# A change to a kernel

A Trainium2 kernel in raw Bass. Each change is traced through the code before it is run; then its result is given, and at the end why.

## The inputs

From the reference program:

~~~python
kernel_name = 'mk_gnn_resnorm_d1_gnn_r8_a45830'
_drawn_inputs = setup_inputs
def setup_inputs(seed: int=0):
    np.random.seed(seed)
    _w = jnp.asarray
    def _rec_inputs():
        import jax
        import jax.numpy as jnp
        _gk = jax.random.key(seed)
        x = -0.000202 + 1 * jax.random.normal(jax.random.fold_in(_gk, 1), (6250, 128), jnp.float32)
        src = jax.random.randint(jax.random.fold_in(_gk, 2), (200000,), 0, 6250, jnp.int32)
        dst = jax.random.randint(jax.random.fold_in(_gk, 3), (200000,), 0, 6250, jnp.int32)
        _o = jnp.argsort(dst, stable=True)
        src = src[_o]
        dst = dst[_o]
        edge_type_3 = jax.random.randint(jax.random.fold_in(_gk, 12), (200000,), 0, 3, jnp.int32)
        return (x, src, dst, edge_type_3)
    x, src, dst, edge_type_3 = _rec_inputs()
    def _L0_gnn_setup():
        import jax, jax.numpy as jnp
        import numpy as np
        N_NODES = 6250
        N_EDGES = 37500
        INPUT_DIM = 128
        HIDDEN_DIM = 256
        NUM_HEADS = 8
        HEAD_DIM = HIDDEN_DIM // NUM_HEADS
        NUM_EDGE_TYPES = 3
        key = jax.random.key(seed)
        ks = jax.random.split(key, 12)
        s_in = 1.0 / np.sqrt(INPUT_DIM)
        s_hid = 1.0 / np.sqrt(HIDDEN_DIM)
        return {'node_features': jax.random.normal(ks[0], (N_NODES, INPUT_DIM), jnp.float32), 'edges': jax.random.randint(ks[1], (N_EDGES, 2), 0, N_NODES), 'edge_types': jax.random.randint(ks[2], (N_EDGES,), 0, NUM_EDGE_TYPES), 'Wq': jax.random.normal(ks[3], (HIDDEN_DIM, INPUT_DIM), jnp.float32) * s_in, 'bq': jax.random.normal(ks[4], (HIDDEN_DIM,), jnp.float32) * s_in, 'Wk': jax.random.normal(ks[5], (HIDDEN_DIM, INPUT_DIM), jnp.float32) * s_in, 'bk': jax.random.normal(ks[6], (HIDDEN_DIM,), jnp.float32) * s_in, 'Wv': jax.random.normal(ks[7], (HIDDEN_DIM, INPUT_DIM), jnp.float32) * s_in, 'bv': jax.random.normal(ks[8], (HIDDEN_DIM,), jnp.float32) * s_in, 'edge_emb': jax.random.normal(ks[9], (NUM_EDGE_TYPES, HIDDEN_DIM), jnp.float32), 'Wo': jax.random.normal(ks[10], (INPUT_DIM, HIDDEN_DIM), jnp.float32) * s_hid, 'bo': jax.random.normal(ks[11], (INPUT_DIM,), jnp.float32) * s_hid}
    _L0_gnn_all = _L0_gnn_setup()
    _L0_gnn_in = {k: v for k, v in _L0_gnn_all.items() if k in ('Wq', 'bq', 'Wk', 'bk', 'Wv', 'bv', 'edge_emb', 'Wo', 'bo')}
    del _L0_gnn_all
    return {'x': x, 'src': src, 'dst': dst, 'edge_type_3': edge_type_3, 'L0_gnn_Wq': _L0_gnn_in['Wq'], 'L0_gnn_bq': _L0_gnn_in['bq'], 'L0_gnn_Wk': _L0_gnn_in['Wk'], 'L0_gnn_bk': _L0_gnn_in['bk'], 'L0_gnn_Wv': _L0_gnn_in['Wv'], 'L0_gnn_bv': _L0_gnn_in['bv'], 'L0_gnn_edge_emb': _L0_gnn_in['edge_emb'], 'L0_gnn_Wo': _L0_gnn_in['Wo'], 'L0_gnn_bo': _L0_gnn_in['bo']}
def setup_inputs(seed=0):
    import zlib
    import numpy as np
    out = dict(_drawn_inputs(seed))
    spreads = {}
    factors = {'L0_gnn_bq': 5.462, 'L0_gnn_bk': 5.102}
    for name, (base, spread) in spreads.items():
        noise = np.random.default_rng([zlib.crc32(name.encode()), seed]).standard_normal(out[name].shape)
        drawn = base * np.exp(spread * noise) if base else spread * noise
        out[name] = jnp.asarray(drawn.astype(out[name].dtype))
    for name, factor in factors.items():
        out[name] = (out[name] * factor).astype(out[name].dtype)
    return out
~~~

## The kernel

This version passes the check below. Parts that the changes do not touch are left out, as marked.

~~~python
import numpy as np
import concourse.bass as bass
from concourse import mybir
from contextlib import ExitStack
FP32 = mybir.dt.float32
BF16 = mybir.dt.bfloat16
I32 = mybir.dt.int32
U32 = mybir.dt.uint32
ALU = mybir.AluOpType
ACT = mybir.ActivationFunctionType
AX = mybir.AxisListType
P = 128
N = 6250
E = 200000
D = 128
HD = 256
H = 8
DH = HD // H
KINDS = 3
NT = -(-N // P)
TAIL = N - (NT - 1) * P
EPS = 1e-5
SCALE = 1.0 / float(np.sqrt(np.float32(DH)))
GT = 8
GROUPS = 2 * (-(-E // (2 * GT * P)))
ET = GROUPS * GT
EFULL = E // P
HI = NT + 1
PADKEY = NT * P + P - 1
KCOLS = KINDS * NT
SLOTS = 8
BLOCKS = (E + (SLOTS - 1) * N) // SLOTS
NS = -(-BLOCKS // P)
# ... lines 34 to 39 stand in the diff
    with ExitStack() as ctx:
        def sb(name, shape, dt=FP32, c=ctx):
            return c.enter_context(nc.sbuf_tensor(name, shape, dt))
        def sem(name):
            return ctx.enter_context(nc.semaphore(name))
        q_tab = nc.dram_tensor("q_tab", [NT * P, HD], FP32).ap()
        kv_tab = nc.dram_tensor("kv_tab", [NT * P, 2 * HD], FP32).ap()
        key_rows = nc.dram_tensor("key_rows", [ET, P], I32).ap()
        rec = nc.dram_tensor("rec", [NS * SUP, 2], I32).ap()
        sums = nc.dram_tensor("sums", [TROWS, HD], FP32).ap()
# ... lines 50 to 52 left out
        iota_row_i = sb("iota_row_i", [P, KCOLS], I32)
        iota_row = sb("iota_row", [P, KCOLS], BF16)
        part_i = sb("part_i", [P, 1], I32)
        part_f = sb("part_f", [P, 1])
        blk_i = sb("blk_i", [P, 1], I32)
        blk_f = sb("blk_f", [P, 1])
        own = sb("own", [P, BPT])
        trash = sb("trash", [P, 1])
        wot = sb("wot", [P, 2, D])
        perm = sb("perm", [P, P])
        kindw = sb("kindw", [P, KINDS, D])
        key_c = sb("key_c", [P, ET])
        dst_c = sb("dst_c", [P, ET])
        lo_c = sb("lo_c", [P, ET])
        hi_c = sb("hi_c", [P, ET])
# ... lines 68 to 74 stand in the diff
            wl = sb("wl", [P, 6, D], FP32, c0)
            wt = sb("wt", [P, 6 * P], FP32, c0)
            bias = sb("bias", [P, 3, HD], FP32, c0)
            wol = sb("wol", [P, HD], FP32, c0)
            bob = sb("bob", [P, D], FP32, c0)
            embt = sb("embt", [P, KINDS, 2], FP32, c0)
            xin = sb("xin", [P, 2, D], FP32, c0)
# ... lines 82 to 88 stand in the diff
            HALF = 3 * HD // 2
            weights_in, emb_in, bias_in = sem("weights_in"), sem("emb_in"), sem("bias_in")
            consts, wt_done, wo_done, wo_copied = sem("consts"), sem("wt_done"), sem("wo_done"), sem("wo_copied")
            wt_copied, kindw_done, pads_set = sem("wt_copied"), sem("kindw_done"), sem("pads_set")
            x_in = [sem("x_in0"), sem("x_in1")]
            x_turned, xt_copied, qkv_done, qkv_biased = sem("x_turned"), sem("xt_copied"), sem("qkv_done"), sem("qkv_biased")
            qkv_out = [sem("qkv_out0"), sem("qkv_out1")]
            inits_out, fill_set = sem("inits_out"), sem("fill_set")
            block = c0.enter_context(nc.Block())
            @block.sync
            def _(sp):
# ... lines 100 to 102 left out
                for i, b in enumerate((bq, bk, bv)):
                    sp.dma_start(bias[:, i, :], b.unsqueeze(0).to_broadcast([P, HD])).then_inc(bias_in, 16)
                sp.dma_start(bob[:, :], bo.unsqueeze(0).to_broadcast([P, D])).then_inc(bias_in, 16)
                def load_x(t, par, rows):
                    sp.dma_start(xin[0:rows, par, :], x[bass.ds(t * P, rows), :]).then_inc(x_in[par], 16)
                def store_qkv(t, par):
                    sp.wait_ge(qkv_biased, t + 1)
                    sp.sem_inc(pass_sp, 1)
                    sp.dma_start(q_tab[bass.ds(t * P, P), :], qkv[:, par, 0:HD]).then_inc(qkv_out[par], 16)
                    sp.dma_start(kv_tab[bass.ds(t * P, P), :], qkv[:, par, HD:]).then_inc(qkv_out[par], 16)
# ... lines 113 to 115 left out
                with sp.Fori(0, NT // 2 - 1) as i:
# ... lines 117 to 126 left out
            def _(gp):
                gp.memset(ident[:, :], 0.0).then_inc(pads_gp := sem("pads_gp"), 1)
                gp.memset(below[:, :], 1.0).then_inc(pads_gp, 1)
                gp.memset(above[:, :], 1.0).then_inc(pads_gp, 1)
                gp.iota(part_i[:, :], pattern=[[0, 1]], base=0, channel_multiplier=1).then_inc(consts, 1)
                gp.iota(iota_row_i[:, :], pattern=[[1, KCOLS]], base=0, channel_multiplier=0).then_inc(consts, 1)
                gp.wait_ge(pads_gp, 3)
                gp.affine_select(out=ident[:, :], in_=ident[:, :], compare_op=ALU.not_equal, fill=1.0,
                                 base=0, pattern=[[-1, P]], channel_multiplier=1).then_inc(consts, 1)
                gp.affine_select(out=below[:, :], in_=below[:, :], compare_op=ALU.is_gt, fill=0.0,
                                 base=0, pattern=[[-1, P]], channel_multiplier=1).then_inc(consts, 1)
                gp.affine_select(out=above[:, :], in_=above[:, :], compare_op=ALU.is_gt, fill=0.0,
                                 base=0, pattern=[[1, P]], channel_multiplier=-1).then_inc(consts, 1)
                with nc.allow_non_contiguous_dma(reason="768 elements, once"):
                    for k in range(KINDS):
                        gp.dma_start(embt[:, k, :], emb[k, :].rearrange("(c p) -> p c", p=P)).then_inc(emb_in, 16)
# ... lines 143 to 149 stand in the diff
                              zero[:, :].unsqueeze(1).to_broadcast([P, nfull, HD])).then_inc(inits_out, 16)
                act.dma_start(sums[nfull * P:TROWS, :], zero[0:TROWS - nfull * P, :]).then_inc(inits_out, 16)
                def copy_xt(t, par):
                    act.wait_ge(x_turned, t + 1)
                    act.activation(xt[:, par, :], px[:, par, 0:P], ACT.Copy).then_inc(xt_copied, 1)
                with act.Fori(0, NT // 2) as i:
                    for par in range(2):
                        copy_xt(2 * i + par, par)
                copy_xt(NT - 1, 0)
                act.wait_ge(inits_out, 48)
            @block.tensor
            def _(pe):
                pe.wait_ge(consts, 5)
                pe.wait_ge(weights_in, 64)
                for c in range(6):
                    last = pe.transpose(pw[:, c * P:(c + 1) * P], wl[:, c, :], ident[:, :])
                last.then_inc(wt_done, 1)
                pe.wait_ge(wt_copied, 1)
                for c in range(2):
                    last = pe.transpose(pw[:, c * P:(c + 1) * P], wol[:, c * P:(c + 1) * P], ident[:, :])
                last.then_inc(wo_done, 1)
                pe.wait_ge(wo_copied, 1)
                pe.wait_ge(emb_in, 16 * KINDS)
                for k in range(KINDS):
                    for c in range(2):
                        last = pe.matmul(pw[:, k * D:(k + 1) * D], embt[:, k, c:c + 1].to_broadcast([P, P]),
                                         wot[:, c, :], start=(c == 0), stop=(c == 1))
                last.then_inc(kindw_done, 1)
                def tile(t, par, early):
                    pe.wait_ge(x_in[par], 16 * (t // 2 + 1) if isinstance(t, int) else 8 * (t - par) + 16)
# ... lines 180 to 183 left out
                    for c in range(2):
                        last = pe.matmul(pq[:, par, c, 0:HALF], xt[:, par, :], wt[:, c * HALF:(c + 1) * HALF],
# ... lines 186 to 194 left out
            def _(dve):
                chain = [0]
                def link(ins):
                    chain[0] += 1
                    ins.then_inc(DCH, 1)
                    dve.wait_ge(DCH, chain[0])
# ... lines 201 to 212 left out
                for i in range(BT):
                    last = dve.tensor_copy(perm[:, 32 * i:32 * i + 32].rearrange("p (b q k) -> p b q k", b=2, q=4),
# ... lines 215 to 236 left out
        with ExitStack() as c1:
# ... lines 238 to 253 left out
            hist = c1.enter_context(nc.psum_tensor("hist", [P, 512], FP32))
            pre = c1.enter_context(nc.psum_tensor("pre", [P, 512], FP32))
            pads1, edges_in, rows_out = sem("pads1"), sem("edges_in"), sem("rows_out")
            raw_f, turned, cols_done = sem("raw_f"), sem("turned"), sem("cols_done")
# ... lines 258 to 271 left out
            def _(pe):
# ... lines 273 to 283 left out
                def count(g, par):
                    pe.wait_ge(onehots, g + 1)
                    for k in range(GT):
                        last = pe.matmul(hist[:, 0:KCOLS], oh_lo[:, par, k, :], oh_kh[:, par, k, :],
# ... lines 288 to 295 left out
            def _(dve):
                chain = [0]
                def link(ins):
                    chain[0] += 1
                    ins.then_inc(DCH, 1)
                    dve.wait_ge(DCH, chain[0])
# ... lines 302 to 328 left out
                def onehot(g, par, first):
# ... lines 330 to 334 left out
                    for k in range(GT):
                        dve.tensor_scalar(oh_lo[:, par, k, :], iota_row[:, 0:P], win[:, par, 0, k:k + 1], None, ALU.is_equal)
                        last = dve.tensor_scalar(oh_kh[:, par, k, :], iota_row[:, :], win[:, par, 1, k:k + 1], None, ALU.is_equal)
# ... lines 338 to 361 left out
        with ExitStack() as c2:
# ... lines 363 to 386 left out
            def _(sp):
                def load(g, par, first):
                    if not first:
                        sp.wait_ge(krow_read, g - 1)
                        sp.sem_inc(pass_sp, 1)
                    sp.dma_start(krow[:, par, :], key_rows[bass.ds(g * GT, GT), :].rearrange("t e -> (t e)")
                                 .unsqueeze(0).to_broadcast([P, GT * P])).then_inc(krow_in[par], 16)
# ... lines 394 to 446 left out
            def _(dve):
                chain = [0]
                def link(ins):
                    chain[0] += 1
                    ins.then_inc(DCH, 1)
                    dve.wait_ge(DCH, chain[0])
                def step(g, par, do_oh, do_sel, gs=None, early=False):
                    q = 1 - par
                    if do_oh:
                        for n, a in enumerate((key_c, dst_c, lo_c, hi_c)):
                            last = dve.tensor_copy(win2[:, par, n, :], a[:, bass.ds(g * GT, GT)])
# ... lines 458 to 460 left out
                    for k in range(GT):
                        if do_oh:
                            dve.tensor_scalar(oh_e[:, par, k, :], iota_row[:, 0:P], win2[:, par, 2, k:k + 1], None, ALU.is_equal)
                            dve.tensor_scalar(oh_h[:, par, k, :], iota_row[:, 0:HI], win2[:, par, 3, k:k + 1], None, ALU.is_equal)
                            last = dve.tensor_scalar(oh_t[:, par, k, :], lrow[:, k * P:(k + 1) * P], part_f[:, 0:1], None, ALU.is_equal)
                            if k == GT - 1:
                                last.then_inc(ohs, 1)
                            last = dve.scalar_tensor_tensor(junk[:, k, :], krow[:, par, k * P:(k + 1) * P], win2[:, par, 0, k:k + 1],
                                                            below[:, :], ALU.is_equal, ALU.mult, accum_out=within[:, par, k:k + 1])
                            if k == GT - 1:
                                last.then_inc(krow_read, 1)
                        if do_sel:
                            dve.wait_ge(looked, gs * GT + k + 1)
                            last = dve.scalar_tensor_tensor(junk_s[:, k, :], iota_row[:, 0:HI], win2[:, q, 3, k:k + 1],
                                                            look[:, k % 4, 0:HI], ALU.is_equal, ALU.mult,
                                                            accum_out=base[:, q, k:k + 1])
                            last.then_inc(selected, 1)
                    if do_sel:
                        dve.wait_ge(selected, gs * GT + GT)
                        link(dve.tensor_tensor(sl[:, :], base[:, q, :], within[:, q, :], ALU.add))
                        if not early:
                            dve.wait_ge(scattered[q], (GT * 16) * (gs // 2) if isinstance(gs, int) else (GT * 8) * (gs - q))
# ... lines 483 to 491 left out
                    dve.sem_clear(DCH)
                    chain[0] = 0
                step(0, 0, True, False)
                step(1, 1, True, True, 0, True)
                step(2, 0, True, True, 1, True)
                step(3, 1, True, True, 2)
                with dve.Fori(2, GROUPS // 2) as i:
                    for par in range(2):
# ... lines 500 to 507 stand in the diff
            qd = sb("qd", [P, 2, TPS, 4, H * BPT], FP32, c3)
            valid = sb("valid", [P, TPS], FP32, c3)
            mask = sb("mask", [P, 2, TPS, BPT], FP32, c3)
            kt = sb("kt", [P, 2, BT * HD], FP32, c3)
            sc = sb("sc", [P, BT * HD], FP32, c3)
            se = sb("se", [P, BT, H, H], FP32, c3)
            ex = sb("ex", [P, BT, H, H], FP32, c3)
            mx = sb("mx", [P, BT, H], FP32, c3)
            den = sb("den", [P, BT, H], FP32, c3)
            rm = sb("rm", [P, BT, H, BPT], FP32, c3)
# ... lines 518 to 645 stand in the diff
                    n = 2 * s + b
                    if b == 0:
                        pe.wait_ge(q_spread, s + 1)
                    pe.wait_ge(k_turned, n + 1)
                    if not isinstance(n, int) or n >= 2:
                        pe.wait_ge(shifted, n - 1)
                    for i in range(BT):
# ... lines 653 to 778 stand in the diff
            sq = kv[:, :, :, :].rearrange("p a b c -> p (a b c)")[:, 0:NT * D].rearrange("p (t d) -> p t d", d=D)
            ms = sb("ms", [P, RING, HD], FP32, c4)
            mst = sb("mst", [P, 2, HD], FP32, c4)
            stat = sb("stat", [P, 3, NT], FP32, c4)
            pt4 = c4.enter_context(nc.psum_tensor("pt4", [P, 2, 512], FP32))
            py4 = c4.enter_context(nc.psum_tensor("py4", [P, 2, 512], FP32))
            x_all, steps, squared, rooted, y_out = sem("x_all"), sem("steps"), sem("squared"), sem("rooted"), sem("y_out")
            centred, cleared, varied = sem("centred"), sem("cleared"), sem("varied")
            ms_in = [sem(f"ms_in{i}") for i in range(RING)]
            ms_turned, mst_copied, out_done, x_added = sem("ms_turned"), sem("mst_copied"), sem("out_done"), sem("x_added")
            block = c4.enter_context(nc.Block())
            @block.sync
            def _(sp):
                def load(t, r):
                    sp.dma_start(ms[:, r, :], sums[bass.ds(t * P, P), :]).then_inc(ms_in[r], 16)
                for r in range(RING):
                    load(r, r)
                sp.wait_ge(cleared, 1)
                sp.dma_start(xs[:, 0:NT - 1, :], x[0:(NT - 1) * P, :].rearrange("(t p) d -> p t d", p=P)).then_inc(x_all, 16)
                sp.dma_start(xs[0:TAIL, NT - 1, :], x[(NT - 1) * P:N, :]).then_inc(x_all, 16)
                with sp.Fori(1, NT // RING) as i:
                    for r in range(RING):
                        sp.wait_ge(ms_turned, RING * i + r - 3)
                        sp.sem_inc(pass_sp, 1)
                        load(RING * i + r, r)
                sp.wait_ge(ms_turned, NT - RING)
                load(NT - 1, 0)
                sp.wait_ge(steps, 1)
                sp.dma_start(out[0:(NT - 1) * P, :].rearrange("(t p) d -> p t d", p=P), xs[:, 0:NT - 1, :]).then_inc(y_out, 16)
                sp.dma_start(out[(NT - 1) * P:N, :], xs[0:TAIL, NT - 1, :]).then_inc(y_out, 16)
                sp.wait_ge(y_out, 32)
            @block.tensor
            def _(pe):
                def tile(t, r, uses_r, first):
                    k = r % 2
                    pe.wait_ge(ms_in[r], 16 * uses_r)
                    for c in range(2):
                        last = pe.transpose(pt4[:, k, c * P:(c + 1) * P], ms[:, r, c * P:(c + 1) * P], ident[:, :])
# ... lines 817 to 820 left out
                    for c in range(2):
                        last = pe.matmul(py4[:, k, 0:D], mst[:, k, c * P:(c + 1) * P], wot[:, c, :], start=(c == 0), stop=(c == 1))
# ... lines 823 to 847 left out
            def _(dve):
                chain = [0]
                def link(ins):
                    chain[0] += 1
                    ins.then_inc(DCH, 1)
                    dve.wait_ge(DCH, chain[0])
# ... lines 854 to 857 left out
                for k in range(KINDS):
                    for t in range(NT):
                        last = dve.scalar_tensor_tensor(xs[:, t, :], kindw[:, k, :], counts[:, k, t:t + 1], xs[:, t, :], ALU.mult, ALU.add)
                    link(last)
                def add(t, k):
# ... lines 863 to 896 left out
~~~

## The check

Each version is built for the chip and then run in the instruction-level simulator with its race detector on. The run must end, and the outputs must be finite and agree with the reference within bounds. A version can fail by a data race, a semaphore race, a deadlock, NaN or inf, wrong values, a read of memory that it has not written, or a refusal by the build. The simulator fills memory that was never written with NaN and refuses most reads of bytes that still belong to an earlier tile. The race detector takes semaphore waits and drains, with what follows from them, as order. Queue order serves between TensorE's matmuls and transposes, except in the row-tile case below; on another engine it does not order a compute instruction's write after an earlier compute instruction's read, whatever the distance. It also counts as data races, when nothing orders them, two engines on one PSUM bank and 32-partition quadrant, reads included; two matmuls from different row tiles of one tiling mode into one bank and quadrant; and two Pool instructions in which different Q7 cores both read or both write the same 16 partitions, the cores being counted from each operand's start partition. A wait on an engine's compute instruction covers its earlier compute instructions. Most reads of SBUF or PSUM bytes last written under another tensor's name are refused, padding included.

## Change 1, to the kernel above

~~~diff
--- before.py
+++ after.py
@@ -34,6 +34,7 @@
 TPS = SLOTS
 SUP = P * SLOTS
 BT = 4
+RB = 8
 BPT = 4
 TROWS = N + P
 def build(nc, x, src, dst, kind, wq, bq, wk, bk, wv, bv, emb, wo, bo, out):
@@ -68,7 +69,7 @@
         cid_c = sb("cid_c", [P, ET])
         counts = sb("counts", [P, KINDS, NT])
         first_slot = sb("first_slot", [P, HI])
-        kv = sb("kv", [P, 4, BT, 2 * HD])
+        kv = sb("kv", [P, RB, BT, 2 * HD])
         DCH = sem("DCH")
         pass_sp, pass_pool, pass_pe = sem("pass_sp"), sem("pass_pool"), sem("pass_pe")
         with ExitStack() as c0:
@@ -82,7 +83,7 @@
             xt = sb("xt", [P, 2, P], FP32, c0)
             qkv = sb("qkv", [P, 2, 3 * HD], FP32, c0)
             zero = sb("zero", [P, HD], FP32, c0)
-            fill = kv[:, :, :, :].rearrange("p a b c -> p (a b c)").bitcast(I32)
+            fill = kv[:, :, :, :].rearrange("p a b c -> p (a b c)")[:, 0:NS * SUP * 2 // P].bitcast(I32)
             pw = c0.enter_context(nc.psum_tensor("pw", [P, 1024], FP32))
             px = c0.enter_context(nc.psum_tensor("px", [P, 2, 512], FP32))
             pq = c0.enter_context(nc.psum_tensor("pq", [P, 2, 2, 512], FP32))
@@ -143,7 +144,7 @@
             @block.scalar
             def _(act):
                 act.wait_ge(fill_set, 1)
-                act.dma_start(rec.rearrange("(p s) f -> p (s f)", p=P), fill[:, 0:NS * SUP * 2 // P]).then_inc(inits_out, 16)
+                act.dma_start(rec.rearrange("(p s) f -> p (s f)", p=P), fill).then_inc(inits_out, 16)
                 act.wait_ge(fill_set, 2)
                 nfull = TROWS // P
                 act.dma_start(sums[0:nfull * P, :].rearrange("(t p) d -> p t d", p=P),
@@ -500,8 +501,8 @@
                         step(2 * i + par, par, True, True, 2 * i + par - 1)
                 step(GROUPS, 0, False, True, GROUPS - 1)
         with ExitStack() as c3:
-            slot_rec = sb("slot_rec", [P, 2, TPS, 2], I32, c3)
-            blk_src = sb("blk_src", [P, 2, 1], I32, c3)
+            slot_rec = sb("slot_rec", [P, 4, TPS, 2], I32, c3)
+            blk_src = sb("blk_src", [P, 4, 1], I32, c3)
             src_f = sb("src_f", [P, 2, 1], FP32, c3)
             qg = sb("qg", [P, 2, HD], FP32, c3)
             qt = sb("qt", [P, TPS, H * BPT], FP32, c3)
@@ -518,128 +519,154 @@
             at = sb("at", [P, 2, BT, H, H * BPT], FP32, c3)
             ad = sb("ad", [P, 2, BT * H, 4, H * BPT], FP32, c3)
             mt = sb("mt", [P, 2, HD], FP32, c3)
-            same = sb("same", [P, 2, P], FP32, c3)
+            same = sb("same", [P, 4, P], FP32, c3)
             src_b = sb("src_b", [P, 1], FP32, c3)
             early_n = sb("early_n", [P, 1], FP32, c3)
             keep = sb("keep", [P, 2], FP32, c3)
             junk3 = sb("junk3", [P, P], FP32, c3)
             row_f = sb("row_f", [P, 1], FP32, c3)
-            row_i = sb("row_i", [P, 2, 1], I32, c3)
+            row_i = sb("row_i", [P, 4, 1], I32, c3)
             summed = sb("summed", [P, 2, HD], FP32, c3)
             ps = c3.enter_context(nc.psum_tensor("ps", [P, 2, BT * HD], FP32))
             po = c3.enter_context(nc.psum_tensor("po", [P, 2, 512], FP32))
             prow = c3.enter_context(nc.psum_tensor("prow", [P, 512], FP32))
             psum_b = c3.enter_context(nc.psum_tensor("psum_b", [P, 512], FP32))
-            rec_in = [sem("rec_in0"), sem("rec_in1")]
+            rec_in = [sem(f"rec_in{i}") for i in range(4)]
             q_in = [sem("q_in0"), sem("q_in1")]
-            kv_in = [sem(f"kv_in{i}") for i in range(4)]
-            added, kv_clear = sem("added"), sem("kv_clear")
+            kv_in = [sem(f"kv_in{i}") for i in range(RB)]
+            added, kv_clear, late_clear = sem("added"), sem("kv_clear"), sem("late_clear")
             q_turned, q_spread, k_turned, scored = sem("q_turned"), sem("q_spread"), sem("k_turned"), sem("scored")
             shifted, exped, weighed, spread, valued = sem("shifted"), sem("exped"), sem("weighed"), sem("spread"), sem("valued")
             src_floated, src_rowed, same_built = sem("src_floated"), sem("src_rowed"), sem("same_built")
             m_turned, blocks_summed, summed_copied = sem("m_turned"), sem("blocks_summed"), sem("summed_copied")
+            ADD_LAG = 6
             block = c3.enter_context(nc.Block())
-            def supertiles(eng, body):
-                for s in range(4):
-                    body(s, s % 2)
-                with eng.Fori(2, NS // 2) as i:
-                    for par in range(2):
-                        body(2 * i + par, par)
-                for s in range(NS // 2 * 2, NS + 2):
-                    body(s, s % 2)
+            def supertiles(body, first, last, peel=4):
+                for s in range(first, peel):
+                    body(s, s % 4)
+                return peel // 4, (NS - 1) // 4
+            def rest(body, last):
+                for s in range((NS - 1) // 4 * 4, last):
+                    body(s, s % 4)
             def has(s, lag):
                 return not isinstance(s, int) or 0 <= s - lag < NS
-            def uses(s, par, n):
-                return n * (s // 2 + 1) if isinstance(s, int) else n // 2 * (s - par) + n
+            def uses(s, k, ring, n):
+                return n * (s // ring + 1) if isinstance(s, int) else n // ring * (s - k) + n
             @block.sync
             def _(sp):
-                def load(s, par):
+                def load(s, k):
                     if not has(s, 0):
                         return
-                    if has(s, 2):
-                        sp.wait_ge(k_turned, 2 * s - 2)
+                    if has(s, 4):
+                        sp.wait_ge(k_turned, 2 * s - 6)
                         sp.sem_inc(pass_sp, 1)
-                    sp.dma_start(slot_rec[:, par, :, :].rearrange("p j f -> p (j f)"),
-                                 rec[bass.ds(s * SUP, SUP), :].rearrange("(p j) f -> p (j f)", p=P)).then_inc(rec_in[par], 16)
+                    sp.dma_start(slot_rec[:, k, :, :].rearrange("p j f -> p (j f)"),
+                                 rec[bass.ds(s * SUP, SUP), :].rearrange("(p j) f -> p (j f)", p=P)).then_inc(rec_in[k], 16)
                     view = rec[bass.ds(s * SUP, SUP), 1].rearrange("(q b o j) -> q b o j", q=4, b=BPT, o=SLOTS)[:, :, 0, :]
                     with nc.allow_non_contiguous_dma(reason="one source a block"):
                         for q in range(4):
-                            sp.dma_start(blk_src[32 * q:32 * q + 32, par, :],
-                                         view[q].rearrange("b j -> j b").unsqueeze(2)).then_inc(rec_in[par], 16)
-                supertiles(sp, load)
+                            sp.dma_start(blk_src[32 * q:32 * q + 32, k, :],
+                                         view[q].rearrange("b j -> j b").unsqueeze(2)).then_inc(rec_in[k], 16)
+                lo, hi = supertiles(load, 0, NS)
+                with sp.Fori(lo, hi) as i:
+                    for k in range(4):
+                        load(4 * i + k, k)
+                rest(load, NS)
             @block.gpsimd
             def _(gp):
-                gp.wait_ge(kv_clear, 1)
-                def body(s, par):
+                def body(s, k):
+                    par = k % 2
                     if has(s, 0):
-                        gp.wait_ge(rec_in[par], uses(s, par, 80))
+                        gp.wait_ge(rec_in[k], uses(s, k, 4, 80))
                         gp.sem_inc(pass_pool, 1)
                         if has(s, 2):
                             gp.wait_ge(q_turned, s - 1)
                             gp.sem_inc(pass_pool, 1)
                         gp.indirect_dma_start(out=qg[:, par, :], out_offset=None, in_=q_tab,
-                                              in_offset=bass.IndirectOffsetOnAxis(ap=blk_src[:, par, :].bitcast(U32), axis=0),
+                                              in_offset=bass.IndirectOffsetOnAxis(ap=blk_src[:, k, :].bitcast(U32), axis=0),
                                               bounds_check=N - 1, oob_is_err=False).then_inc(q_in[par], 16)
                         for b in range(2):
-                            r = 2 * par + b
-                            if has(s, 2):
-                                gp.wait_ge(valued, 2 * s + b - 3)
+                            r = 2 * k + b
+                            if has(s, 4):
+                                gp.wait_ge(valued, 2 * s + b - 7)
                                 gp.sem_inc(pass_pool, 1)
                             for i in range(BT):
                                 gp.indirect_dma_start(out=kv[:, r, i, :], out_offset=None, in_=kv_tab,
                                                       in_offset=bass.IndirectOffsetOnAxis(
-                                                          ap=slot_rec[:, par, BT * b + i, 0:1].bitcast(U32), axis=0),
+                                                          ap=slot_rec[:, k, BT * b + i, 0:1].bitcast(U32), axis=0),
                                                       bounds_check=N - 1, oob_is_err=False).then_inc(kv_in[r], 16)
-                    if has(s, 2):
-                        gp.wait_ge(summed_copied, s - 1)
+                    if has(s, ADD_LAG):
+                        d = s - ADD_LAG
+                        gp.wait_ge(summed_copied, d + 1)
                         gp.sem_inc(pass_pool, 1)
-                        if has(s, 3):
-                            gp.wait_ge(added, 16 * (s - 2))
+                        if has(d, 1):
+                            gp.wait_ge(added, 16 * d)
                             gp.sem_inc(pass_pool, 1)
-                        gp.indirect_dma_start(out=sums, out_offset=bass.IndirectOffsetOnAxis(ap=row_i[:, par, :].bitcast(U32), axis=0),
-                                              in_=summed[:, par, :], in_offset=None, bounds_check=TROWS - 1,
+                        gp.indirect_dma_start(out=sums, out_offset=bass.IndirectOffsetOnAxis(
+                                                  ap=row_i[:, (k - ADD_LAG) % 4, :].bitcast(U32), axis=0),
+                                              in_=summed[:, (k - ADD_LAG) % 2, :], in_offset=None, bounds_check=TROWS - 1,
                                               oob_is_err=True, compute_op=ALU.add).then_inc(added, 16)
-                supertiles(gp, body)
+                gp.wait_ge(kv_clear, 1)
+                gp.sem_inc(pass_pool, 1)
+                for s in range(2):
+                    body(s, s)
+                gp.memset(kv[:, 4:, :, :].rearrange("p a b c -> p (a b c)"), 0.0).then_inc(late_clear, 1)
+                gp.wait_ge(late_clear, 1)
+                gp.sem_inc(pass_pool, 1)
+                lo, hi = supertiles(body, 2, NS + ADD_LAG, 8)
+                with gp.Fori(lo, hi) as i:
+                    for k in range(4):
+                        body(4 * i + k, k)
+                rest(body, NS + ADD_LAG)
                 gp.wait_ge(added, 16 * NS)
             @block.scalar
             def _(act):
                 def exp(n):
                     act.wait_ge(shifted, n + 1)
                     if not isinstance(n, int) or n >= 1:
-                        act.wait_ge(weighed, n)
+                        act.wait_ge(weighed, 2 * n)
                     act.activation(ex[:, :, :, :].rearrange("p a g h -> p (a g h)"),
                                    se[:, :, :, :].rearrange("p a g h -> p (a g h)"), ACT.Exp, scale=SCALE).then_inc(exped, 1)
                 def spread_at(n, b):
-                    act.wait_ge(weighed, n + 1)
                     if not isinstance(n, int) or n >= 2:
                         act.wait_ge(valued, n - 1)
-                    for q in range(4):
-                        r = slice(32 * q, 32 * q + 32)
-                        last = act.activation(ad[r, b, :, q, :], at[r, b, :, :, :].rearrange("p i g c -> p (i g) c"), ACT.Copy)
-                    last.then_inc(spread, 1)
-                act.wait_ge(kv_clear, 2)
-                def body(s, par):
-                    if has(s, 1):
-                        exp(2 * s - 1)
-                    if has(s, 2):
-                        act.wait_ge(blocks_summed, s - 1)
-                        if has(s, 4):
-                            act.wait_ge(added, 16 * (s - 3))
-                        act.activation(summed[:, par, :], psum_b[:, 0:HD], ACT.Copy).then_inc(summed_copied, 1)
-                    if has(s, 0):
-                        act.wait_ge(q_turned, s + 1)
-                        if has(s, 2):
-                            act.wait_ge(scored, 2 * s - 2)
+                    for half in range(2):
+                        act.wait_ge(weighed, 2 * n + half + 1)
+                        t = slice(2 * half, 2 * half + 2)
                         for q in range(4):
                             r = slice(32 * q, 32 * q + 32)
-                            last = act.activation(qd[r, par, :, q, :], qt[r, :, :], ACT.Copy)
+                            last = act.activation(ad[r, b, 2 * H * half:2 * H * (half + 1), q, :],
+                                                  at[r, b, t, :, :].rearrange("p i g c -> p (i g) c"), ACT.Copy)
+                        last.then_inc(spread, 1)
+                act.wait_ge(kv_clear, 2)
+                def body(s, k):
+                    par = k % 2
+                    if has(s, 1):
+                        spread_at(2 * s - 2, 0)
+                    if has(s, -1):
+                        act.wait_ge(q_turned, s + 2)
+                        if has(s, 1):
+                            act.wait_ge(scored, 2 * s)
+                        for q in range(4):
+                            r = slice(32 * q, 32 * q + 32)
+                            last = act.activation(qd[r, 1 - par, :, q, :], qt[r, :, :], ACT.Copy)
                         last.then_inc(q_spread, 1)
+                    if has(s, 3):
+                        act.wait_ge(blocks_summed, s - 2)
+                        if has(s, 5):
+                            act.wait_ge(added, 16 * (s - 4))
+                        act.activation(summed[:, 1 - par, :], psum_b[:, 0:HD], ACT.Copy).then_inc(summed_copied, 1)
+                    if has(s, 0):
+                        exp(2 * s)
                     if has(s, 1):
                         spread_at(2 * s - 1, 1)
                     if has(s, 0):
-                        exp(2 * s)
-                        spread_at(2 * s, 0)
-                supertiles(act, body)
+                        exp(2 * s + 1)
+                lo, hi = supertiles(body, -1, NS + 3, 8)
+                with act.Fori(lo, hi) as i:
+                    for k in range(4):
+                        body(4 * i + k, k)
+                rest(body, NS + 3)
             @block.tensor
             def _(pe):
                 def scores(s, par, b):
@@ -653,126 +680,178 @@
                         last = pe.matmul(ps[:, b, i * HD:(i + 1) * HD], qd[:, par, BT * b + i, :, :].rearrange("p q c -> p (q c)"),
                                          kt[:, b, i * HD:(i + 1) * HD], start=True, stop=True)
                     last.then_inc(scored, 1)
-                def values(s, par, b):
+                def values(s, k, b):
                     n = 2 * s + b
-                    pe.wait_ge(spread, n + 1)
                     if b == 0 and has(s, 2):
                         pe.wait_ge(m_turned, s - 1)
-                    for g in range(H):
-                        for i in range(BT):
-                            last = pe.matmul(po[32 * i:32 * i + 32, par, P * b:P * b + P],
-                                             kv[:, 2 * par + b, i, HD + g * DH:HD + (g + 1) * DH],
-                                             ad[:, b, H * i + g, :, :].rearrange("p q c -> p (q c)"),
-                                             start=(g == 0), stop=(g == H - 1), tile_position=(0, 32 * i))
+                    for half in range(2):
+                        pe.wait_ge(spread, 2 * n + half + 1)
+                        pe.sem_inc(pass_pe, 1)
+                        for g in range(H):
+                            for i in range(2 * half, 2 * half + 2):
+                                last = pe.matmul(po[32 * i:32 * i + 32, k % 2, P * b:P * b + P],
+                                                 kv[:, 2 * k + b, i, HD + g * DH:HD + (g + 1) * DH],
+                                                 ad[:, b, H * i + g, :, :].rearrange("p q c -> p (q c)"),
+                                                 start=(g == 0), stop=(g == H - 1), tile_position=(0, 32 * i))
                     last.then_inc(valued, 1)
-                def body(s, par):
+                def body(s, k):
+                    par = k % 2
                     if has(s, 0):
                         scores(s, par, 0)
-                    if has(s, 1):
-                        values(s - 1, 1 - par, 1)
+                    if has(s, 3):
+                        pe.wait_ge(m_turned, s - 2)
+                        if has(s, 4):
+                            pe.wait_ge(summed_copied, s - 3)
+                        pe.matmul(psum_b[:, 0:HD], same[:, (k - 3) % 4, :], mt[:, 1 - par, :], start=True, stop=True).then_inc(blocks_summed, 1)
+                    if has(s, 2):
+                        values(s - 2, (k - 2) % 4, 1)
                     if has(s, 0):
+                        scores(s, par, 1)
                         pe.wait_ge(src_floated, s + 1)
                         if has(s, 1):
                             pe.wait_ge(same_built, s)
                         pe.matmul(prow[:, 0:P], src_f[:, par, :].to_broadcast([P, P]), perm[:, :], start=True, stop=True)
                         pe.matmul(prow[:, P:P + 1], perm[:, :], src_f[:, par, :], start=True, stop=True).then_inc(src_rowed, 1)
-                        scores(s, par, 1)
-                        values(s, par, 0)
                     if has(s, 1):
-                        pe.wait_ge(m_turned, s)
-                        if has(s, 2):
-                            pe.wait_ge(summed_copied, s - 1)
-                        pe.matmul(psum_b[:, 0:HD], same[:, 1 - par, :], mt[:, 1 - par, :], start=True, stop=True).then_inc(blocks_summed, 1)
-                supertiles(pe, body)
+                        values(s - 1, (k - 1) % 4, 0)
+                lo, hi = supertiles(body, 0, NS + 3)
+                with pe.Fori(lo, hi) as i:
+                    for k in range(4):
+                        body(4 * i + k, k)
+                rest(body, NS + 3)
             @block.vector
             def _(dve):
                 chain = [0]
-                def link(ins):
+                def tick(ins):
                     chain[0] += 1
                     ins.then_inc(DCH, 1)
-                    dve.wait_ge(DCH, chain[0])
+                    return chain[0]
+                def link(ins):
+                    dve.wait_ge(DCH, tick(ins))
                 dve.memset(qg[:, :, :], 0.0)
-                dve.memset(kv[:, :, :, :].rearrange("p a b c -> p (a b c)"), 0.0).then_inc(kv_clear, 1)
+                dve.memset(kv[:, 0:4, :, :].rearrange("p a b c -> p (a b c)"), 0.0).then_inc(kv_clear, 1)
                 dve.memset(qd[:, :, :, :, :].rearrange("p a j q c -> p (a j q c)"), 0.0)
                 dve.memset(ad[:, :, :, :, :].rearrange("p a j q c -> p (a j q c)"), 0.0).then_inc(kv_clear, 1)
-                def turn_k(s, par, b):
-                    r = 2 * par + b
+                def turn_k(s, k, b):
+                    r = 2 * k + b
                     n = 2 * s + b
-                    dve.wait_ge(kv_in[r], uses(s, par, 64))
-                    if has(s, 1):
+                    dve.wait_ge(kv_in[r], uses(s, k, 4, 64))
+                    if not isinstance(n, int) or n >= 2:
                         dve.wait_ge(scored, n - 1)
                     dve.transpose(kt[:, b, :].rearrange("p (i c) -> p i c", i=BT), kv[:, r, :, 0:HD]).then_inc(k_turned, 1)
-                def shift(s, par, b):
+                def select_and_weigh(s, par, b):
                     n = 2 * s + b
-                    dve.wait_ge(scored, n + 1)
-                    link(dve.transpose(sc[:, :], ps[:, b, :]))
+                    new = has(s, 0)
+                    old = has(s, 1) if b == 0 else has(s, 0)
+                    old_par = par if b == 1 else 1 - par
                     v = sc[:, :].rearrange("p (m b) -> p m b", b=BPT)
                     f = se[:, :, :, :].rearrange("p a g h -> p (a g h)")
-                    if not isinstance(n, int) or n >= 1:
-                        dve.wait_ge(exped, n)
-                    link(dve.tensor_scalar(f, v[:, :, 0], own[:, 0:1], None, ALU.mult))
-                    for k in range(1, BPT):
-                        link(dve.scalar_tensor_tensor(f, v[:, :, k], own[:, k:k + 1], f, ALU.mult, ALU.add))
-                    link(dve.tensor_reduce(mx[:, :, :], se[:, :, :, :].rearrange("p a g h -> p a h g"), AX.X, ALU.max))
-                    dve.tensor_tensor(se[:, :, :, :], se[:, :, :, :], mx[:, :, :].unsqueeze(2).to_broadcast([P, BT, H, H]),
-                                      ALU.subtract).then_inc(shifted, 1)
-                def weigh(s, par, b):
-                    n = 2 * s + b
-                    dve.wait_ge(exped, n + 1)
-                    link(dve.tensor_reduce(den[:, :, :], ex[:, :, :, :].rearrange("p a g h -> p a h g"), AX.X, ALU.add))
-                    link(dve.reciprocal(den[:, :, :], den[:, :, :]))
-                    link(dve.tensor_tensor(rm[:, :, :, :], den[:, :, :].unsqueeze(3).to_broadcast([P, BT, H, BPT]),
-                                           mask[:, par, BT * b:BT * b + BT, :].unsqueeze(2).to_broadcast([P, BT, H, BPT]), ALU.mult))
-                    if has(s, 1):
-                        dve.wait_ge(spread, n - 1)
-                    for i in range(BT):
-                        last = dve.tensor_tensor(at[:, b, i, :, :].rearrange("p g (h b) -> p g h b", h=H),
+                    def select(k):
+                        if k == 0:
+                            return tick(dve.tensor_scalar(f, v[:, :, 0], own[:, 0:1], None, ALU.mult))
+                        return tick(dve.scalar_tensor_tensor(f, v[:, :, k], own[:, k:k + 1], f, ALU.mult, ALU.add))
+                    def attention(i):
+                        return dve.tensor_tensor(at[:, 1 - b, i, :, :].rearrange("p g (h b) -> p g h b", h=H),
                                                  ex[:, i, :, :].unsqueeze(3).to_broadcast([P, H, H, BPT]),
                                                  rm[:, i, :, :].unsqueeze(1).to_broadcast([P, H, H, BPT]), ALU.mult)
-                    last.then_inc(weighed, 1)
-                def build_same(s, par):
+                    if new:
+                        dve.wait_ge(scored, n + 1)
+                        turned = tick(dve.transpose(sc[:, :], ps[:, b, :]))
+                    if old:
+                        dve.wait_ge(exped, n)
+                        summed_up = tick(dve.tensor_reduce(den[:, :, :], ex[:, :, :, :].rearrange("p a g h -> p a h g"), AX.X, ALU.add))
+                    if new:
+                        dve.wait_ge(DCH, turned)
+                        chosen = select(0)
+                    if old:
+                        dve.wait_ge(DCH, summed_up)
+                        inverted = tick(dve.reciprocal(den[:, :, :], den[:, :, :]))
+                    if new:
+                        dve.wait_ge(DCH, chosen)
+                        chosen = select(1)
+                    if old:
+                        dve.wait_ge(DCH, inverted)
+                        weights = tick(dve.tensor_tensor(rm[:, :, :, :], den[:, :, :].unsqueeze(3).to_broadcast([P, BT, H, BPT]),
+                                                         mask[:, old_par, BT * (1 - b):BT * (1 - b) + BT, :].unsqueeze(2)
+                                                         .to_broadcast([P, BT, H, BPT]), ALU.mult))
+                    if new:
+                        dve.wait_ge(DCH, chosen)
+                        chosen = select(2)
+                    if old:
+                        dve.wait_ge(DCH, weights)
+                        if not isinstance(n, int) or n >= 3:
+                            dve.wait_ge(spread, 2 * n - 4)
+                        attention(0)
+                    if new:
+                        dve.wait_ge(DCH, chosen)
+                        chosen = select(3)
+                    if old:
+                        attention(1).then_inc(weighed, 1)
+                    if new:
+                        dve.wait_ge(DCH, chosen)
+                        most = tick(dve.tensor_reduce(mx[:, :, :], se[:, :, :, :].rearrange("p a g h -> p a h g"), AX.X, ALU.max))
+                    if old:
+                        attention(2)
+                    if new:
+                        dve.wait_ge(DCH, most)
+                        dve.tensor_tensor(se[:, :, :, :], se[:, :, :, :], mx[:, :, :].unsqueeze(2).to_broadcast([P, BT, H, H]),
+                                          ALU.subtract).then_inc(shifted, 1)
+                    if old:
+                        attention(3).then_inc(weighed, 1)
+                def build_same(s, k):
                     dve.wait_ge(src_rowed, s + 1)
+                    if has(s, 4):
+                        dve.wait_ge(blocks_summed, s - 3)
                     link(dve.tensor_copy(src_b[:, :], prow[:, P:P + 1]))
-                    dve.tensor_scalar(same[:, par, :], prow[:, 0:P], src_b[:, :], None, ALU.is_equal)
+                    dve.tensor_scalar(same[:, k, :], prow[:, 0:P], src_b[:, :], None, ALU.is_equal)
                     dve.tensor_scalar(keep[:, 1:2], src_b[:, :], float(N), None, ALU.is_lt)
                     dve.tensor_tensor(row_f[:, :], src_b[:, :], trash[:, :], ALU.subtract)
                     link(dve.scalar_tensor_tensor(junk3[:, :], prow[:, 0:P], src_b[:, :], below[:, :], ALU.is_equal,
                                                   ALU.mult, accum_out=early_n[:, :]))
                     link(dve.scalar_tensor_tensor(keep[:, 0:1], early_n[:, :], 0.0, keep[:, 1:2], ALU.is_equal, ALU.mult))
                     link(dve.scalar_tensor_tensor(row_f[:, :], row_f[:, :], keep[:, 0:1], trash[:, :], ALU.mult, ALU.add))
+                    if has(s, 4):
+                        dve.wait_ge(added, 16 * (s - 3))
+                    dve.tensor_copy(row_i[:, k, :], row_f[:, :]).then_inc(same_built, 1)
+                def body(s, k):
+                    par = k % 2
+                    ahead = (k + 1) % 4
+                    if has(s, -1):
+                        dve.wait_ge(q_in[1 - par], uses(s + 1, 1 - par, 2, 16))
+                        if has(s, 0):
+                            dve.wait_ge(q_spread, s + 1)
+                        dve.transpose(qt[:, :, :].rearrange("p j (h b) -> p h j b", h=H),
+                                      qg[:, 1 - par, :].rearrange("p (h j b) -> p h j b", h=H, j=TPS)).then_inc(q_turned, 1)
+                        if has(s, 1):
+                            dve.wait_ge(src_rowed, s)
+                        dve.tensor_copy(src_f[:, 1 - par, :], blk_src[:, ahead, :]).then_inc(src_floated, 1)
+                        valid_set = tick(dve.tensor_scalar(valid[:, :], slot_rec[:, ahead, :, 0], float(N), None, ALU.is_lt))
+                    select_and_weigh(s, par, 0)
+                    if has(s, -1):
+                        dve.wait_ge(DCH, valid_set)
+                        tick(dve.tensor_tensor(mask[:, 1 - par, :, :], valid[:, :].unsqueeze(2).to_broadcast([P, TPS, BPT]),
+                                               own[:, :].unsqueeze(1).to_broadcast([P, TPS, BPT]), ALU.mult))
+                        turn_k(s + 1, ahead, 0)
                     if has(s, 2):
-                        dve.wait_ge(added, 16 * (s - 1))
-                    dve.tensor_copy(row_i[:, par, :], row_f[:, :]).then_inc(same_built, 1)
-                def body(s, par):
-                    if has(s, 1):
-                        shift(s - 1, 1 - par, 1)
+                        dve.wait_ge(valued, 2 * s - 2)
+                        if has(s, 4):
+                            dve.wait_ge(blocks_summed, s - 3)
+                        dve.transpose(mt[:, par, :], po[:, par, 0:HD].rearrange("p (r h b) -> p h r b", r=TPS, h=H))\
+                           .then_inc(m_turned, 1)
+                    select_and_weigh(s, par, 1)
+                    if has(s, -1):
+                        turn_k(s + 1, ahead, 1)
                     if has(s, 0):
-                        dve.wait_ge(q_in[par], uses(s, par, 16))
-                        if has(s, 1):
-                            dve.wait_ge(q_spread, s)
-                        dve.transpose(qt[:, :, :].rearrange("p j (h b) -> p h j b", h=H),
-                                      qg[:, par, :].rearrange("p (h j b) -> p h j b", h=H, j=TPS)).then_inc(q_turned, 1)
-                        turn_k(s, par, 0)
-                    if has(s, 1):
-                        weigh(s - 1, 1 - par, 1)
-                        build_same(s - 1, 1 - par)
-                    if has(s, 0):
-                        dve.tensor_copy(src_f[:, par, :], blk_src[:, par, :]).then_inc(src_floated, 1)
-                        link(dve.tensor_scalar(valid[:, :], slot_rec[:, par, :, 0], float(N), None, ALU.is_lt))
-                        link(dve.tensor_tensor(mask[:, par, :, :], valid[:, :].unsqueeze(2).to_broadcast([P, TPS, BPT]),
-                                               own[:, :].unsqueeze(1).to_broadcast([P, TPS, BPT]), ALU.mult))
-                        shift(s, par, 0)
-                        turn_k(s, par, 1)
-                        weigh(s, par, 0)
-                    if has(s, 1):
-                        dve.wait_ge(valued, 2 * s)
-                        if has(s, 3):
-                            dve.wait_ge(blocks_summed, s - 2)
-                        dve.transpose(mt[:, 1 - par, :], po[:, 1 - par, 0:HD].rearrange("p (r h b) -> p h r b", r=TPS, h=H))\
-                           .then_inc(m_turned, 1)
+                        build_same(s, k)
+                    if chain[0]:
+                        dve.wait_ge(DCH, chain[0])
                     dve.sem_clear(DCH)
                     chain[0] = 0
-                supertiles(dve, body)
+                lo, hi = supertiles(body, -1, NS + 2)
+                with dve.Fori(lo, hi) as i:
+                    for k in range(4):
+                        body(4 * i + k, k)
+                rest(body, NS + 2)
         with ExitStack() as c4:
             RING = 4
             xs = sb("xs", [P, NT, D], FP32, c4)
~~~

### Trace

1. Hunks in order.
- `RB = 8`; `kv` grows to `[P, 8, 4, 512]` fp32.
- `fill` is sliced to `NS * SUP * 2 // P` columns at its definition; the `rec` DMA sends it whole.
- `slot_rec`, `blk_src`, `same`, `row_i` get 4 slots; `rec_in` 4, `kv_in` 8 semaphores; new `late_clear`, `ADD_LAG = 6`.
- `supertiles`/`rest`/`uses` unroll by 4.
- SP: reload waits `k_turned >= 2s-6`.
- Pool: 8-slot `kv` ring, memset of `kv[:, 4:]`, scatter lagged by 6.
- ACT and PE: `weighed` and `spread` count twice per half-supertile n; stages shifted.
- DVE: `tick`, merged `select_and_weigh`, memset of `kv[:, 0:4]` only, lookahead of one supertile.

2. Constants. BLOCKS = 243750 // 8 = 30468, NS = 30. `fill` is 480 columns, 128 × 480 = 30720 × 2, matching `rec`. Loops end at hi = 7, so trips cover s up to 27 and `rest` starts at 28. `uses` with symbolic s: 20(s-k)+80, 16(s-k)+64, 8(s+1-(1-par))+16, each equal to the integer form (s=8, k=0: 240 = 80·3).

3. SBUF in stage c3, bytes per partition. `kv` 65536. `qd` 8192, `kt` 8192, `sc` 4096, `se`+`ex` 2048, `at` 8192, `ad` 32768, `qg`, `mt`, `same`, `summed` 2048 each, `qt` 1024, small tiles under 2 KiB: about 75 KB. Persistent: five edge columns of ET = 1568 fp32 give 31360, the rest about 7 KB. Total near 180 KB against about 208 KiB usable per the Trainium skill, "SBUF — State Buffer". The tiles of c1 and c2 are in lines left out, so those totals cannot be formed. PSUM is unchanged at 4+2+1+1 banks.

4. First writes of `kv[:, 4:]`. Pool bodies 0 and 1 gather into r = 0..3, zeroed before `kv_clear` 1. The Pool memset covers r = 4..7, and `gp.wait_ge(late_clear, 1)` precedes body 2, whose gathers target r = 4, 5. Readers wait on `kv_in[r]`. Reuse at s=4, r=0 waits `valued >= 1`, which is `values(0, ·, 0)`; `k_turned` 1 precedes it through `scored`, `weighed`, `spread`. `sq` spans 6272 columns, inside r = 0..3.

5. Record ring. `load(4)` waits `k_turned >= 2`, which is `turn_k(0, 0, 1)` in DVE body -1. That follows the DVE reads of `blk_src[:, 0]` and `slot_rec[:, 0]`, and the waits on `q_in[0]`, `kv_in[0]`, `kv_in[1]`, so the gathers reading those offsets are complete. The `qg` gather of s waits `q_turned >= s-1`, the transpose of s-2, same parity.

6. Counts. In `select_and_weigh(s, par, b)` the old half is n-1: b=0 uses `at[:, 1]`, mask parity `1 - par`, columns 4..7; b=1 uses `at[:, 0]`, columns 0..3. `weighed` reaches 2m+1 and 2m+2 for half m; `exp(n)` waits 2n, the end of half n-1's reads of `ex`; `spread_at` waits `2n+half+1`. The `at` overwrite for half m = n-1 waits `spread >= 2n-4 = 2(m-2)+2`, the last read of that slot. At s=30, b=0, only `old` runs, for half 59; b=1 does nothing.

7. Deadlock test at the middle trip s=10. DVE waits: `q_spread` 11 (ACT body 9, needs `q_turned` 11 from DVE 9); `scored` 21 (PE 10 start, needs `shifted` 19, DVE 9); `exped` 20 (ACT 9 end); `spread` 36 (ACT 9); `valued` 18 (PE 10, needs `spread` 36 and `m_turned` 8); `exped` 21 (ACT 10, after `spread_at(18)`, `q_turned` 12, `blocks_summed` 8, `added` 96, `shifted` 21); `src_rowed` 11; `added` 112. Scatter d=6 is issued in Pool body 12, which needs `q_turned` 11, `valued` 18 at most and `summed_copied` 7 (ACT 9). All are produced earlier than the waiting points, so no cycle forms. Pool body 11 feeds `turn_k(11)`, needing `q_turned` 10 and `valued` 16 for its gathers and `summed_copied` 6 for its scatter.

8. Block sums. `mt[:, par]` in body s holds s-2 and waits `blocks_summed >= s-3`, the reader of s-4. `psum_b` alternates through `summed_copied >= s-3` and `blocks_summed >= s-2`. `summed[:, 1-par]` for d = s-3 waits `added >= 16(d-1)`. Does the sum matmul for d read `same[:, d%4]` after its write? PE body d+1 waits `same_built >= d+1`, earlier in the PE stream than body d+3, for d ≤ 28. For d=29, PE body 30 has `has(30, 0)` false, so `same_built` 30 is never awaited. The matmul in PE body 32 waits `m_turned >= 30`, the DVE transpose in body 31, later than `build_same(29)` in body 29, and a wait covers earlier DVE instructions. The same chain through `summed_copied` 30 orders `row_i[:, 1]` before the last scatter.

9. DVE same-engine hazards; queue order does not order a write after a read here. `den`, `rm`, `sc`, `mx`, `se` are taken across consecutive calls.
- `sc` transpose in call n+1: last read is `select(3)` of call n, awaited by `wait_ge(DCH, chosen)`.
- `select(0)` overwrites `se`: `exped >= n` is awaited first when `old`; at n=0 nothing precedes.
- `den` reduce: last reader is the `rm` product, awaited through `weights`.
- `rm` write in call n+1 against `attention(2)`, `attention(3)` of call n: waits on `turned`, `summed_up`, `inverted` of call n+1 are on later DVE instructions and cover them.
- `mx` write against the earlier subtract: covered by `chosen`.
- `valid`: read by the mask tick, covered by the closing `wait_ge(DCH, chain[0])`.
- `mask[:, 1-par]` written in body s after call (s, 0), whose `rm` product reads that parity for half 2s-1; `wait_ge(DCH, weights)` precedes the write.

10. `sem_clear(DCH)`: every ticked increment is at or below `chain[0]`, which is awaited; bodies with no ticks clear zero. Out-of-order waits on smaller values pass on a single in-order producer.

11. `src_f[:, 1-par]` for s+1 waits `src_rowed >= s`, the reader s-1. `prow` is rewritten after `same_built >= s`. `qd[:, 1-par]` waits `scored >= 2s`, both halves of s-1; `kv_clear` 2 covers the `qd`, `ad` memsets. `kt[:, b]` waits `scored >= n-1`.

12. PSUM `po`. Halves write quadrants 0,1 then 2,3, each with its own `start` at g=0; b=1 starts after b=0 has finished in the same quadrant, and a start clears bits, not data, per the Trainium skill, "PSUM — Partial Sum Buffer". The DVE read of bank s%2 waits `valued >= 2s-2`; the next write there, `values(s, ·, 0)`, waits `m_turned >= s-1`. `values(s-1, ·, 0)` uses the other bank. `ps[:, b]` keeps its `shifted` wait. `ad` halves slice 16 rows, matching 2×8 from `at`.

13. Weighing. No printed access lacks an ordering wait and the counts agree at first, middle and last trips. The riskiest new access is the last read of `same[:, 1]` in PE body 32, closed by `pe.wait_ge(m_turned, s - 2)`. Residual risks are the extra 32 KiB in the unseen stages and register or loop limits from the larger bodies. The version is expected to pass.

Verdict before the run: it passes the check (chance of passing: 66 in 100).

### Result

The version passed the check.

## Why change 1 passed

A near version failed with a semaphore race:

~~~text
SemaphoreRace: DVE (I-4514) clears semaphore 100:DCH from 2 to 0 but is not ordered after these increments of it, which may then land after it:
  DVE (I-4509) (incremented it to 2)
~~~

From that version to this one:

~~~diff
--- before.py
+++ after.py
@@ -844,4 +844,6 @@
                     if has(s, 0):
                         build_same(s, k)
+                    if chain[0]:
+                        dve.wait_ge(DCH, chain[0])
                     dve.sem_clear(DCH)
                     chain[0] = 0
~~~

The most fragile place is `dve.sem_clear(DCH)` at the end of each DVE body. Before the change every `DCH` increment in these bodies came from `link`, which waits on it at once, so none was outstanding at the clear. The new `tick` increments without waiting, and the `mask` product is ticked and never awaited by name.

Bodies 0 to 239 (NS is 239) still await their last ticked value, in `build_same` or at `weights`. Body -1 does not: both `select_and_weigh` calls do nothing, `has(-1, 2)` and `has(-1, 0)` are false, so only `valid_set` (1, awaited) and the `mask` tick (2, not awaited) exist. `turn_k(0, 0, 0)` and `turn_k(0, 0, 1)` wait only on `kv_in`.

The near version's message fits that count: `DCH` is cleared "from 2 to 0" and is not ordered after I-4509, which "incremented it to 2", the `mask` product, since body -1 is the only body whose clear starts from 2. The rule comes from the message: a clear must be ordered after every increment of that semaphore, and following it in the queue was not accepted. `if chain[0]: dve.wait_ge(DCH, chain[0])` supplies the order and also puts that `mask` write before its read in body 0. The Trainium skill, "PSUM — Partial Sum Buffer", agrees in kind: sequencer instructions wait for dispatch, not completion. The effect on a chip was not run.

The trace in hindsight. Step 10 decided it: the closing wait on `chain[0]` orders every tick before the clear, though body -1 was not singled out.

Step 2 was false: 30468 / 128 rounds up to NS = 239, not 30. So `fill` is 3824 columns (128 × 3824 = 239 × 1024 × 2), the loops end at hi = 59 and cover s up to 235, and `rest` starts at 236. The last-trip numbers of steps 6, 8 and 13 are wrong with it: they should read half 477 at s=239, d = 238, PE body 241 waiting `m_turned >= 239`, `same[:, 2]` and `row_i[:, 2]`. The orders argued there hold unchanged.

Step 7: "`valued` 18 (PE 10, needs `spread` 36 and `m_turned` 8)" holds: `valued` 18 ends half 17 = `values(8, ·, 1)`, needing `spread` 2·17+2 = 36, and PE body 10 awaits `m_turned` 8 for the block-sum matmul that stands before it in the same queue. Step 4: "`sq` spans 6272 columns" is 49 × 128 = 6272, correct.

Step 3 rested on left-out c1 and c2 tiles; the pass settles that space and the loop-size doubt.

To carry over. When an increment-and-wait helper is split so that increments are awaited later, count the last increment against the last wait before each `sem_clear`, in every peeled prologue and tail body as well as the steady one.
